# A change to a kernel

A Trainium2 kernel in raw Bass. Each change is traced through the code before it is run; then its result is given, and at the end why.

## The inputs

From the reference program:

~~~python
kernel_name = 'mk_xattn_ffn_d4_seqx_r4_2f8135'
~~~

The reference program's inputs, by name, type and shape:

~~~text
x: float32 [8, 112, 512]
ctx_2048: float32 [8, 375, 512]
mask_BxSx4224_bf0: bool [8, 112, 1056]
L0_xattn_wq: float32 [512, 512]
L0_xattn_wk: float32 [512, 512]
L0_xattn_wv: float32 [512, 512]
L0_xattn_wo: float32 [512, 512]
L0_ffn_w_gate: float32 [2048, 512]
L0_ffn_w_up: float32 [2048, 512]
L0_ffn_w_down: float32 [512, 2048]
L1_xattn_wq: float32 [512, 2048]
L1_xattn_wk: float32 [512, 512]
L1_xattn_wv: float32 [512, 512]
L1_xattn_wo: float32 [2048, 512]
L1_xattn_wk_ctx: float32 [512, 512]
L1_xattn_wv_ctx: float32 [512, 512]
L1_xattn_q_norm_w: float32 [128]
L1_xattn_k_norm_w: float32 [128]
L1_ffn_w_gate: float32 [2048, 512]
L1_ffn_w_up: float32 [2048, 512]
L1_ffn_w_down: float32 [512, 2048]
L2_xattn_Wq: float32 [512, 512]
L2_xattn_Wg: float32 [512, 512]
L2_xattn_bg: float32 [512]
L2_xattn_Wkv: float32 [1024, 512]
L2_xattn_Wo: float32 [512, 512]
L2_ffn_weight: float32 [512, 512]
L2_ffn_bias: float32 [512]
L3_xattn_wq: float32 [512, 512]
L3_xattn_bq: float32 [512]
L3_xattn_wkv: float32 [1024, 512]
L3_xattn_bkv: float32 [1024]
L3_xattn_wp: float32 [512, 512]
L3_xattn_bp: float32 [512]
L3_ffn_gate_cp: float32 [8134]
L3_ffn_up_cp: float32 [8134]
L3_ffn_down_cp: float32 [8134]
~~~

## The kernel

This version passes the check below. Parts that the changes do not touch are left out, as marked.

~~~python
from contextlib import ExitStack
import concourse.bass as bass
from concourse import mybir
F32 = mybir.dt.float32
BF16 = mybir.dt.bfloat16
ALU = mybir.AluOpType
ACT = mybir.ActivationFunctionType
AX = mybir.AxisListType.X
RADD = bass.bass_isa.ReduceOp.add
P = 128
NB, T, D = 8, 112, 512
S, SP, NS = 375, 125, 3
KT = D // P
SK = S + T
F = 2048
FT, FC = F // P, F // 512
HD, NH, NG = 128, 16, 4
HW = 32
# ... lines 19 to 22 left out
KEYS = [(0, SP), (SP, SP), (2 * SP, SP), (S, T)]
class Ring:
    def __init__(self, filled, drained, banks, order):
        self.sem_filled, self.sem_drained = filled, drained
        slot = {n: banks[j % len(banks)][0] for j, (n, _) in enumerate(order)}
        self.bank = {n: banks[j % len(banks)][1] for j, (n, _) in enumerate(order)}
        self.count, self.before, last = {}, {}, {}
        for i in range(NB + max(lag for _, lag in order)):
            for n, lag in order:
                if 0 <= i - lag < NB:
                    self.before[i - lag, n] = last.get(slot[n])
                    self.count[i - lag, n] = last[slot[n]] = len(self.count) + 1
    def wait_filled(self, eng, b, n):
        eng.wait_ge(self.sem_filled, self.count[b, n])
    def wait_drained(self, eng, b, n):
        eng.wait_ge(self.sem_drained, self.count[b, n])
    def wait_free(self, eng, b, n):
        if self.before[b, n] is not None:
            eng.wait_ge(self.sem_drained, self.before[b, n])
class Chain:
    def __init__(self, sem):
        self.eng, self.sem, self.n = None, sem, 0
# ... lines 45 to 51 left out
class Area:
    def __init__(self, region, at=0):
        self.region, self.at = region, at
    def get(self, n, /, rows=P, dt=F32, **dims):
        words = n if dt is F32 else (n + 1) // 2
        assert self.at + words <= self.region.shape[1], (self.at + words, self.region.shape)
        v = self.region[0:rows, self.at:self.at + words]
        self.at += words
        if dt is not F32:
            v = v.bitcast(dt)
        if dims:
            names = " ".join(dims)
            v = v.rearrange(f"p ({names}) -> p {names}", **dims)
        return v
def transposes(pe, pieces, idn):
    for dst, src in pieces:
        k = src.shape[0]
        ins = pe.transpose(dst, src, idn[0:k, 0:k])
    return ins
def product(pe, dst, pairs):
    for k, (lhs, rhs) in enumerate(pairs):
        ins = pe.matmul(dst, lhs, rhs, start=k == 0, stop=k == len(pairs) - 1)
    return ins
def build(nc, io, out, upto=8):
    with ExitStack() as ctx:
        def sb(name, shape, dt=F32):
            return ctx.enter_context(nc.sbuf_tensor(name, shape, dt))
        def dram(name, shape, dt=F32):
            return nc.dram_tensor(name, shape, dt, kind="Internal").ap()
        sems = {}
        def sem(name):
# ... lines 83 to 89 stand in the diff
        WK = sb("WK", [P, 11264])
        small = sb("small", [P, 3200 // 4])
        xr = X[0:T, :].rearrange("p (b d) -> p b d", b=NB)
        sm = Area(small)
        ident = sm.get(P)
        identb = sm.get(P, dt=BF16)
        ones = sm.get(P)
        neghalf = sm.get(4)
        knw = sm.get(1)
        bk3 = sm.get(KT)
        headmask = sm.get(4)
        wsum = sm.get(32, m=8, c=4)
        wtot = sm.get(16, m=8, c=2)
# ... lines 103 to 107 left out
        tok = sm.get(64)
        blockmask = sm.get(P)
        d_k1 = dram("d_k1", [P, NB, NG * S])
        d_v1 = dram("d_v1", [SP, NB, NS * D])
        d_kv2 = dram("d_kv2", [P, NB, KT * 132])
        d_k3 = dram("d_k3", [P, NB, KT * S])
        d_v3 = dram("d_v3", [SP, NB, NS * D])
# ... lines 115 to 119 left out
        def rings(stage, a_banks, a_order, d_banks, d_order, o_banks=None, o_order=None):
            def ring(tag, banks, order):
                return Ring(sem(f"{stage}_{tag}_filled"), sem(f"{stage}_{tag}_drained"),
                            [(i, bank[i]) for i in banks], order)
            rs = [ring("act", a_banks, a_order), ring("dve", d_banks, d_order)]
            if o_order:
                rs.append(ring("out", o_banks, o_order))
            return rs
# ... lines 128 to 130 left out
        dve_chain, pool_chain = Chain(sem("dve_step")), Chain(sem("pool_step"))
# ... lines 132 to 156 left out
        def add_to_x(dve, ring, b, scale=None):
            ring.wait_filled(dve, b, "y")
            y = ring.bank["y"][0:T, :]
            if scale is None:
                ins = dve.tensor_tensor(xr[:, b, :], y, xr[:, b, :], ALU.add)
            else:
                ins = dve.scalar_tensor_tensor(xr[:, b, :], y, scale, xr[:, b, :], ALU.mult, ALU.add)
            ins.then_inc(ring.sem_drained, 1)
        def iterations(lags):
            for i in range(NB + lags - 1):
                yield [i - lag if 0 <= i - lag < NB else None for lag in range(lags)]
# ... lines 168 to 181 left out
        def context_part():
# ... lines 183 to 199 left out
            a_order, d_order, steps = [], [], []
# ... lines 201 to 236 left out
            def store(sp, b):
                for ring, g, name, dst, src in (
# ... lines 239 to 243 left out
                    ring.wait_drained(sp, b, g)
                    sp.dma_start(dst, src.rearrange("p a e -> p (a e)")).then_inc(sem(name), 16)
            def pe(pe):
                for b in range(NB):
                    pe.wait_ge(sem(f"context_ctxT{b % 2}"), 16 * (b // 2 + 1))
                    for name in steps:
# ... lines 250 to 255 left out
                        ring = dve_ring if kind in ("k2", "v3", "kv") else act_ring
                        dst = ring.bank[name]
                        if kind in ("k1", "v1", "k2", "v2", "v3"):
                            w = dict(k1=wk1, v1=wv1, k2=wkv2[:, :, 0:D], v2=wkv2[:, :, D:2 * D],
                                     v3=wkv3[:, :, D:2 * D])[kind]
                            ring.wait_free(pe, b, name)
                            ins = product(pe, dst[0:SP, :], [(ctxT[:, b % 2, kt, j * SP:(j + 1) * SP], w[:, kt, :])
                                                             for kt in range(KT)])
                        elif kind == "T":
                            pe.wait_ge(sem("context_kn"), NS * b + j + 1)
                            ring.wait_free(pe, b, name)
                            ins = transposes(pe, [(dst[:, g * SP:(g + 1) * SP], kn[:, g * P:(g + 1) * P])
                                                  for g in range(NG)], ident)
                        elif kind == "k3":
                            ring.wait_free(pe, b, name)
                            ins = product(pe, dst[:, 0:S], [(wkv3[:, kt, j * P:(j + 1) * P], ctxT[:, b % 2, kt, :])
                                                            for kt in range(KT)])
                        else:
# ... lines 274 to 276 left out
                            ring.wait_free(pe, b, name)
# ... lines 278 to 283 left out
                        ins.then_inc(ring.sem_filled, 1)
            def act(act):
                act.wait_ge(sem("context_small"), 16 * 7)
                act.copy(identb, ident).then_inc(sem("context_identb"), 1)
                for b in range(NB):
                    for name, _ in a_order:
# ... lines 290 to 314 left out
                        ins.then_inc(act_ring.sem_drained, 1)
                        if kind == "v2":
# ... lines 317 to 320 left out
                            act.activation(ex, low, ACT.Exp).then_inc(sem("context_exp"), 1)
# ... lines 322 to 329 left out
            def dve(dve):
                link = dve_chain.on(dve)
                dve.wait_ge(sem("context_small"), 16 * 7)
                for b in range(NB):
                    for s in range(NS):
# ... lines 335 to 350 left out
                        dve.scalar_tensor_tensor(fk[:, s, :], k2, 0.0, ex, ALU.max, ALU.add
                                                 ).then_inc(dve_ring.sem_drained, 1)
# ... lines 353 to 355 left out
                        dve.tensor_tensor(v3o[:, s, :], dve_ring.bank[f"v3_{s}"][0:SP, :], bv3, ALU.add
                                          ).then_inc(dve_ring.sem_drained, 1)
                    for a in range(2):
# ... lines 359 to 366 left out
                        ins.then_inc(dve_ring.sem_drained, 1)
                    if b < 6:
                        dve.wait_ge(sem("context_abs"), b + 1)
                        dve.tensor_reduce(wtot[:, b, 0:1], wsum[:, b, :], AX, ALU.add).then_inc(sem("context_sum"), 1)
# ... lines 371 to 416 left out
        def weights_part():
# ... lines 418 to 490 left out
            def act(act):
# ... lines 492 to 495 left out
                def ways(i):
                    if i >= 2:
                        act.wait_ge(sem("spline_w_ready"), last_group(i - 2) + 1)
                    for j in range(4):
                        ins = act.activation(u[:, i % 2, 0, j * P:(j + 1) * P], way, ACT.Relu,
                                             bias=knot[:, i // 16, 4 * (i % 16) + j:4 * (i % 16) + j + 1])
# ... lines 502 to 584 left out
        def attention0(stage, n):
# ... lines 586 to 590 left out
            qT, kT = A.get(KT * T, kt=KT, t=T), A.get(KT * T, kt=KT, t=T)
# ... lines 592 to 594 left out
            prob = A.get(SK, rows=T)
            probT = A.get(4 * T, i=4, t=T)
            o = A.get(D, rows=T)
            oT = A.get(KT * T, kt=KT, t=T)
            nmax, total, inv = tok[0:T, 0:1], tok[0:T, 2:4], tok[0:T, 4:5]
            scale = float(D) ** -0.5
# ... lines 601 to 675 left out
            def act(act):
# ... lines 677 to 681 left out
                for b0, b1, b2 in iterations(3):
# ... lines 683 to 687 left out
                    if b1 is not None:
# ... lines 689 to 691 left out
                        act.activation(prob, act_ring.bank["s"][0:T, 0:SK], ACT.Exp, bias=nmax, scale=scale,
                                       accum_out=total[:, b1 % 2:b1 % 2 + 1]).then_inc(act_ring.sem_drained, 1)
# ... lines 694 to 733 left out
        def ternary_ffn(stage, n, m0, qb, silu, hadamard):
# ... lines 735 to 739 left out
            xi = A.get(D, rows=T, dt=BF16)
            xiT = A.get(KT * T, dt=BF16, kt=KT, t=T)
# ... lines 742 to 752 left out
            amax, cx, rx = tok[0:T, 0:2], tok[0:T, 2:6], tok[0:T, 6:7]
# ... lines 754 to 759 left out
            both = [g for c in range(FC) for g in ([gates[c], hT_g[c]] if hadamard else [gates[c], hiTs[c]])]
# ... lines 761 to 948 left out
        def attention1(stage, n):
            wq = Area(R1).get(WF, kt=KT, f=F)
            kT = Area(R1, 8192).get(NG * SK, g=NG, k=SK)
# ... lines 952 to 960 left out
            qT = A.get(2 * 4 * T, s=2, h=4, t=T)
            ctxV = A.get(NS * D, rows=SP, n=NS, e=D)
            vnew = A.get(D, rows=T)
            prob = A.get(3 * SK, rows=T, s=3, k=SK)
            probT = A.get(2 * 4 * T, s=2, i=4, t=T)
            o = A.get(D, rows=T)
            oT = A.get(FT * T, ft=FT, t=T)
# ... lines 968 to 973 left out
            nmax = tok[0:T, 20:23]
            total = tok[0:T, 24:32].rearrange("p (s h) -> p s h", s=2)
            inv = tok[0:T, 32:36]
            mx = tok[0:T, 36:39]
# ... lines 978 to 989 left out
            steps = [("kn", 0), ("vn", 0), ("q", 0), ("y", 0), ("kT", 0), ("qT", 0)] + sum(heads, [])
# ... lines 991 to 997 left out
            act_order, pt_order, out_order = [], [], []
            for kind, j in steps:
                lag = lag_of.get(kind, 1)
# ... lines 1001 to 1008 left out
            act_ring, pt_ring, out_ring = rings(stage, range(4), act_order, range(4, 6), pt_order,
# ... lines 1010 to 1054 left out
                            pe.wait_ge(sem(f"{stage}_rotated"), 5 * b + (1 if kind == "kT" else 2 + j))
# ... lines 1056 to 1103 left out
            def act(act):
                x_ready(act, n)
                for i in range(NB + 2):
                    for kind, j in steps:
# ... lines 1108 to 1121 left out
                        elif kind == "s":
                            act.wait_ge(sem(f"{stage}_max"), NH * b + j + 1)
                            act.activation(prob[:, j % 3, :], src[0:T, 0:SK], ACT.Exp, bias=nmax[:, j % 3:j % 3 + 1],
                                           scale=rq[:, (j // 4) % 2, j % 4:j % 4 + 1],
                                           accum_out=total[:, (j // 4) % 2, j % 4:j % 4 + 1]
                                           ).then_inc(act_ring.sem_drained, 1)
                        else:
                            dst = dict(kT=kT[:, :, S:SK], qT=qT[:, j % 2], oT=oT[:, 4 * j:4 * j + 4, :], xnT=xnT)[kind]
                            act.copy(dst, src[:, 0:4 * T].rearrange("p (h t) -> p h t", h=4)
                                     ).then_inc(act_ring.sem_drained, 1)
            def dve(dve):
# ... lines 1133 to 1147 left out
                def rotate(b, name, k, c, s):
                    act_ring.wait_drained(dve, b, name)
                    dve.tensor_reduce(ss, four(sq), AX, ALU.add).then_inc(sem(f"{stage}_squares"), 1)
# ... lines 1151 to 1164 left out
                for i in range(NB + 2):
                    for kind, j in steps:
# ... lines 1167 to 1173 left out
                        elif kind == "s":
# ... lines 1175 to 1177 left out
                            dve.tensor_tensor(nmax[:, j % 3:j % 3 + 1], m, rq[:, (j // 4) % 2, j % 4:j % 4 + 1],
                                              ALU.mult).then_inc(sem(f"{stage}_max"), 1)
                        elif kind == "pT":
                            pt_ring.wait_filled(dve, b, f"pT{j}")
# ... lines 1182 to 1184 left out
                            dve.tensor_copy(probT[0:T, j % 2, NS, :], src[0:T, NS * T:4 * T]
                                            ).then_inc(pt_ring.sem_drained, 1)
                        elif kind == "o" and j % 4 == 3:
# ... lines 1188 to 1190 left out
                            out_ring.wait_filled(dve, b, f"o{g}")
                            if 4 * b + g:
                                k = 4 * b + g - 1
                                act_ring.wait_filled(dve, k // 4, f"oT{k % 4}")
                            dve.tensor_tensor(four(o), out_ring.bank[f"o{g}"][0:T, :].rearrange("p (h e) -> p h e", h=4),
                                              inv.unsqueeze(2).to_broadcast([T, 4, P]), ALU.mult
                                              ).then_inc(out_ring.sem_drained, 1)
# ... lines 1198 to 1221 left out
        def attention2(stage, n):
# ... lines 1223 to 1235 left out
            oT = A.get(KT * T, kt=KT, t=T)
# ... lines 1237 to 1252 left out
            def pe(pe):
                x_ready(pe, n)
                pe.wait_ge(sem(f"{stage}_weights"), 48)
                for b0, b1, b2, b3 in iterations(4):
# ... lines 1257 to 1261 left out
                    if b2 is not None:
                        dve_ring.wait_drained(pe, b2, "q")
                        act_ring.wait_free(pe, b2, "fqT")
                        transposes(pe, [(act_ring.bank["fqT"][:, kt * T:(kt + 1) * T], fq[:, kt * P:(kt + 1) * P])
                                        for kt in range(KT)], ident).then_inc(act_ring.sem_filled, 1)
# ... lines 1267 to 1279 left out
                    if b3 is not None:
                        pe.wait_ge(sem(f"{stage}_o"), b3 + 1)
                        act_ring.wait_free(pe, b3, "oT")
                        transposes(pe, [(act_ring.bank["oT"][:, kt * T:(kt + 1) * T], o[:, kt * P:(kt + 1) * P])
                                        for kt in range(KT)], ident).then_inc(act_ring.sem_filled, 1)
                    if b0 is not None:
                        pe.wait_ge(sem(f"{stage}_xn"), b0 + 1)
                        act_ring.wait_free(pe, b0, "xnT")
                        transposes(pe, [(act_ring.bank["xnT"][:, kt * T:(kt + 1) * T], xn[:, kt * P:(kt + 1) * P])
                                        for kt in range(KT)], ident).then_inc(act_ring.sem_filled, 1)
                    if b3 is not None:
                        act_ring.wait_drained(pe, b3, "oT")
# ... lines 1292 to 1294 left out
            def act(act):
                x_ready(act, n)
                def drain(b, g, dst):
                    act_ring.wait_filled(act, b, g)
                    act.copy(dst, act_ring.bank[g][:, 0:KT * T].rearrange("p (m t) -> p m t", m=KT)
                             ).then_inc(act_ring.sem_drained, 1)
                for b0, b1, b2, b3 in iterations(4):
                    if b1 is not None:
                        act.wait_ge(sem(f"{stage}_low"), b1 + 1)
                        act.activation(ex, low, ACT.Exp).then_inc(sem(f"{stage}_exp"), 1)
                    if b2 is not None:
                        drain(b2, "fqT", fqT)
                    if b1 is not None:
# ... lines 1308 to 1310 left out
                        act.activation(gate[:, b1 % 2, :], gl, ACT.Tanh, scale=0.5).then_inc(sem(f"{stage}_gate"), 1)
                    if b3 is not None:
                        drain(b3, "oT", oT)
                    if b0 is not None:
                        drain(b0, "xnT", xnT)
            def dve(dve):
# ... lines 1317 to 1320 left out
                for b0, b1, b2, b3 in iterations(4):
# ... lines 1322 to 1331 left out
                    if b1 is not None:
# ... lines 1333 to 1335 left out
                        dve.scalar_tensor_tensor(fq, q, 0.0, ex, ALU.max, ALU.add).then_inc(dve_ring.sem_drained, 1)
# ... lines 1337 to 1339 left out
                        dve.tensor_tensor(gl, dve_ring.bank["g"][0:T, :], bg, ALU.add
                                          ).then_inc(dve_ring.sem_drained, 1)
                    if b2 is not None:
                        for a in range(2):
                            dve_ring.wait_filled(dve, b2, f"a{a}")
                            both = dve_ring.bank[f"a{a}"][0:T, 0:264].rearrange("p (c e) -> p c e", c=2)
# ... lines 1346 to 1348 left out
                            if a == 0:
                                if b2:
                                    act_ring.wait_filled(dve, b2 - 1, "oT")
                            for c in range(2):
                                ins = dve.tensor_tensor(
                                    o[:, (2 * a + c) * P:(2 * a + c + 1) * P].rearrange("p (h e) -> p h e", h=4),
                                    both[:, c, 0:P].rearrange("p (h e) -> p h e", h=4),
                                    za[:, c, :].unsqueeze(2).to_broadcast([T, 4, HW]), ALU.mult)
                            ins.then_inc(dve_ring.sem_drained, 1)
# ... lines 1358 to 1369 left out
        def ternary_layer(stage, n):
            w = Area(R1, 6144).get(KT * D, kt=KT, e=D)
            A = Area(WK)
            xn = A.get(D, rows=T)
            xnT = A.get(2 * KT * T, s=2, kt=KT, t=T)
            bias = A.get(D, rows=T)
            t = A.get(D, rows=T)
            act_ring, dve_ring = rings(stage, range(4), [("xnT", 0)], range(4, 8), [("y", 1)])
            updates.append(dve_ring)
            def load(sp):
                sp.dma_start(w.rearrange("p a b -> p (a b)"), d_w2).then_inc(sem(f"{stage}_weights"), 16)
            def sync(sp):
                x_ready(sp, n)
                sp.dma_start(bias, io.bias2.to_broadcast([T, D])).then_inc(sem(f"{stage}_bias"), 16)
            def pe(pe):
                x_ready(pe, n)
                pe.wait_ge(sem(f"{stage}_weights"), 16)
                for b0, b1 in iterations(2):
                    if b0 is not None:
                        pe.wait_ge(sem(f"{stage}_xn"), b0 + 1)
                        act_ring.wait_free(pe, b0, "xnT")
                        transposes(pe, [(act_ring.bank["xnT"][:, kt * T:(kt + 1) * T], xn[:, kt * P:(kt + 1) * P])
                                        for kt in range(KT)], ident).then_inc(act_ring.sem_filled, 1)
                    if b1 is not None:
                        act_ring.wait_drained(pe, b1, "xnT")
                        dve_ring.wait_free(pe, b1, "y")
                        product(pe, dve_ring.bank["y"][0:T, :], [(xnT[:, b1 % 2, kt, :], w[:, kt, :]) for kt in range(KT)]
                                ).then_inc(dve_ring.sem_filled, 1)
            def act(act):
                x_ready(act, n)
                for b in range(NB):
# ... lines 1401 to 1403 left out
                    act.copy(xnT[:, b % 2], act_ring.bank["xnT"][:, 0:KT * T].rearrange("p (m t) -> p m t", m=KT)
                             ).then_inc(act_ring.sem_drained, 1)
            def dve(dve):
# ... lines 1407 to 1410 left out
                for b0, b1 in iterations(2):
# ... lines 1412 to 1415 left out
                        if b0 + 1 < NB:
                            ln_stats(dve, link, n, b0 + 1)
                    if b1 is not None:
                        link(dve.tensor_tensor(xr[:, b1, :], xr[:, b1, :], bias, ALU.add))
                        add_to_x(dve, dve_ring, b1, ws[0:T, 6:7])
            def pool(pool):
                x_ready(pool, n)
                link = pool_chain.on(pool)
                for b in range(NB):
                    ln_power(pool, link, n, b)
            return dict(load=load, sync=sync, pe=pe, act=act, dve=dve, pool=pool)
        def attention3(stage, n):
# ... lines 1428 to 1472 stand in the diff
                    sp.dma_start(w.rearrange("p a b -> p (a b)"), d_wi[i]).then_inc(sem(f"{stage}_weights"), 16)
                    sp.dma_start(s, d_ws[i]).then_inc(sem(f"{stage}_weights"), 16)
            def sync(sp, load_next):
                x_ready(sp, n)
                sp.dma_start(bq, io.bq3.to_broadcast([T, D])).then_inc(sem(f"{stage}_bias"), 16)
# ... lines 1478 to 1488 stand in the diff
                        load_next(sp, b - 1)
            def pe(pe):
                x_ready(pe, n)
                pe.wait_ge(sem(f"{stage}_weights"), 64)
                for i in range(NB + 2):
                    for kind, j, lag in steps:
# ... lines 1495 to 1544 stand in the diff
            def act(act):
                x_ready(act, n)
# ... lines 1547 to 1571 stand in the diff
                ln_stats(dve, link, n, 0)
                dve.wait_ge(sem(f"{stage}_bias"), 32)
                def scale_of(v, c):
                    link(dve.tensor_reduce(am, v, AX, ALU.max, apply_absolute_value=True))
                    link(dve.tensor_scalar(c, am, 1.0 / 127.0, 1e-8, ALU.mult, ALU.max))
                    link(dve.reciprocal(rr, c))
                    link(dve.tensor_scalar(v, v, rr, MAGIC, ALU.mult, ALU.add))
                for i in range(NB + 2):
                    for kind, j, lag in steps:
                        b = i - lag
                        if not 0 <= b < NB:
                            continue
                        if kind == "q":
                            out_ring.wait_filled(dve, b, "q")
                            link(dve.scalar_tensor_tensor(yb, out_ring.bank["q"][0:T, :], cx[:, b % 2:b % 2 + 1], sq,
# ... lines 1587 to 1612 stand in the diff
                            scale_of(xn, cx[:, b % 2:b % 2 + 1])
# ... lines 1614 to 1620 stand in the diff
                                ln_stats(dve, link, n, b + 1)
                        elif kind == "y":
                            out_ring.wait_filled(dve, b, "y")
                            link(dve.tensor_tensor(xr[:, b, :], xr[:, b, :], bp, ALU.add))
                            link(dve.scalar_tensor_tensor(yb, out_ring.bank["y"][0:T, :], co[:, b % 2:b % 2 + 1], sp_,
                                                          ALU.mult, ALU.mult))
                            dve.tensor_tensor(xr[:, b, :], xr[:, b, :], yb, ALU.add).then_inc(out_ring.sem_drained, 1)
            def pool(pool):
                x_ready(pool, n)
                link = pool_chain.on(pool)
                for b in range(NB):
                    ln_power(pool, link, n, b)
            return dict(load=load, sync=sync, pe=pe, act=act, dve=dve, pool=pool)
        def spline_ffn(stage, n):
            W = Area(R0)
            wg, wu = (W.get(WF, kt=KT, f=F) for _ in range(2))
            wd = W.get(WF, ft=FT, e=D)
            A = Area(WK)
# ... lines 1639 to 1645 left out
            act_ring, dve_ring = rings(stage, range(4), order + [("xnT", 0)],
                                       range(4, 8), [(f"u{c}", 1) for c in range(FC)] + [("y", 2)])
            updates.append(dve_ring)
# ... lines 1649 to 1651 left out
            def pe(pe):
                x_ready(pe, n)
                pe.wait_ge(sem(f"{stage}_weights"), 48)
                for b0, b1, b2 in iterations(3):
                    for c in range(FC):
                        if b1 is not None:
                            act_ring.wait_drained(pe, b1, "xnT")
                            for w, ring, g in ((wg, act_ring, f"g{c}"), (wu, dve_ring, f"u{c}")):
                                ring.wait_free(pe, b1, g)
                                product(pe, ring.bank[g][0:T, :],
                                        [(xnT[:, kt, :], w[:, kt, c * 512:(c + 1) * 512]) for kt in range(KT)]
                                        ).then_inc(ring.sem_filled, 1)
                        if b2 is not None:
                            dve_ring.wait_drained(pe, b2, f"u{FC - 1}")
                            act_ring.wait_free(pe, b2, f"h{c}")
                            transposes(pe, [(act_ring.bank[f"h{c}"][:, j * T:(j + 1) * T],
                                             h[:, (4 * c + j) * P:(4 * c + j + 1) * P]) for j in range(4)], ident
                                       ).then_inc(act_ring.sem_filled, 1)
                    if b0 is not None:
                        pe.wait_ge(sem(f"{stage}_xn"), b0 + 1)
                        act_ring.wait_free(pe, b0, "xnT")
                        transposes(pe, [(act_ring.bank["xnT"][:, kt * T:(kt + 1) * T], xn[:, kt * P:(kt + 1) * P])
                                        for kt in range(KT)], ident).then_inc(act_ring.sem_filled, 1)
                    if b2 is not None:
                        act_ring.wait_drained(pe, b2, f"h{FC - 1}")
                        dve_ring.wait_free(pe, b2, "y")
                        product(pe, dve_ring.bank["y"][0:T, :], [(hT[:, ft, :], wd[:, ft, :]) for ft in range(FT)]
                                ).then_inc(dve_ring.sem_filled, 1)
            def act(act):
                x_ready(act, n)
                def drain(b, g, dst):
                    act_ring.wait_filled(act, b, g)
                    act.copy(dst, act_ring.bank[g][:, 0:4 * T].rearrange("p (j t) -> p j t", j=4)
                             ).then_inc(act_ring.sem_drained, 1)
                for b0, b1, b2 in iterations(3):
                    for c in range(FC):
                        if b1 is not None:
# ... lines 1689 to 1693 left out
                            act.copy(gc[:, c % 2, :], src)
                            act.activation(th[:, c % 2, :], src, ACT.Tanh, scale=0.5
                                           ).then_inc(act_ring.sem_drained, 1)
# ... lines 1697 to 1700 left out
            def dve(dve):
# ... lines 1702 to 1704 left out
                for b0, b1, b2 in iterations(3):
# ... lines 1706 to 1711 left out
                    if b1 is not None:
                        for c in range(FC):
# ... lines 1714 to 1720 left out
                            dve.tensor_tensor(piece, dve_ring.bank[f"u{c}"][0:T, :], piece, ALU.mult
                                              ).then_inc(dve_ring.sem_drained, 1)
# ... lines 1723 to 1822 left out
def kernel(**inputs):
# ... lines 1824 to 1845 left out
    a = dict(
# ... lines 1847 to 1862 left out
        ident=np.eye(P, dtype=f32), ones=np.ones((P, P), f32),
# ... lines 1864 to 1875 left out
~~~

## The check

Each version is built for the chip and then run in the instruction-level simulator with its race detector on. The run must end, and the outputs must be finite and agree with the reference within bounds. A version can fail by a data race, a semaphore race, a deadlock, NaN or inf, wrong values, a read of memory that it has not written, or a refusal by the build. The simulator fills memory that was never written with NaN and refuses most reads of bytes that still belong to an earlier tile.

## Change 1, to the kernel above

~~~diff
--- before.py
+++ after.py
@@ -83,7 +83,8 @@
             if name not in sems:
                 sems[name] = ctx.enter_context(nc.semaphore(name))
             return sems[name]
-        bank = [ctx.enter_context(nc.psum_tensor(f"bank{i}", [P, 512], F32)) for i in range(8)]
+        psum = ctx.enter_context(nc.psum_tensor("psum", [P, 8 * 512], F32))
+        bank = [psum[:, i * 512:(i + 1) * 512] for i in range(8)]
         X = sb("X", [P, NB * D])
         R0 = sb("R0", [P, 24576])
         R1 = sb("R1", [P, 12288])
@@ -1428,45 +1429,49 @@
             W = Area(R1, 8192)
             wq, wp = (W.get(KT * D, dt=BF16, kt=KT, e=D) for _ in range(2))
             sq, sp_ = W.get(D, rows=T), W.get(D, rows=T)
+            V = [Area(R1, a * NS * D).get(NS * D, rows=SP, n=NS, e=D) for a in range(2)]
+            qT = Area(R1, 2 * NS * D).get(2 * KT * T, s=2, c=KT, t=T)
             A = Area(WK)
             xn = A.get(D, rows=T)
             xi = A.get(D, rows=T, dt=BF16)
             xiT = A.get(KT * T, dt=BF16, kt=KT, t=T)
             kT = A.get(2 * KT * S, s=2, kt=KT, k=S)
-            V = [Area(R1, a * NS * D).get(NS * D, rows=SP, n=NS, e=D) for a in range(2)]
             q = A.get(D, rows=T)
-            qT = A.get(2 * KT * T, s=2, kt=KT, t=T)
-            prob = A.get(3 * S, rows=T, s=3, k=S)
-            probT = A.get(2 * NS * T, rows=SP, s=2, i=NS, t=T)
+            prob = A.get(6 * S, rows=T, s=3, j=2, k=S)
+            probT = A.get(4 * NS * T, rows=SP, s=2, j=2, i=NS, t=T)
+            oT = A.get(KT * T, c=KT, t=T)
             o = A.get(D, rows=T)
             oi = A.get(D, rows=T, dt=BF16)
             oiT = A.get(KT * T, dt=BF16, kt=KT, t=T)
             bq, bp, yb = A.get(D, rows=T), A.get(D, rows=T), A.get(D, rows=T)
             scale = float(HW) ** -0.5
-            nmax = tok[0:T, 0:3]
-            total = tok[0:T, 4:20], tok[0:T, 48:64]
-            inv = tok[0:T, 20:36]
-            mx, am, rr = tok[0:T, 44:47], tok[0:T, 37:38], tok[0:T, 38:39]
-            cx, co = tok[0:T, 40:42], tok[0:T, 42:44]
+            nmax = tok[0:T, 0:6].rearrange("p (s j) -> p s j", s=3)
+            mx = tok[0:T, 6:10].rearrange("p (s j) -> p s j", s=2)
+            total = tok[0:T, 10:26], tok[0:T, 26:42]
+            inv = tok[0:T, 42:58]
+            am, rr = tok[0:T, 58:59], tok[0:T, 59:60]
+            cx, co = tok[0:T, 60:62], tok[0:T, 62:64]
+            NPAIR = NH // 2
             steps = []
-            for h in range(NH):
-                steps.append(("s", h, 1))
-                steps.append(("pT", h - 2, 1) if h >= 2 else ("pT", NH + h - 2, 2))
-                steps.append(("o", h - 3, 1) if h >= 3 else ("o", NH + h - 3, 2))
-                steps += {4: [("oi", 0, 2)], 6: [("oiT", 0, 2), ("norm", 0, 0)], 7: [("xi", 0, 0)], 8: [("y", 0, 2)],
-                          10: [("xiT", 0, 0)], 11: [("q", 0, 0)], 13: [("qT", 0, 0)]}.get(h, [])
-            act_order, pt_order, out_order = [], [], []
+            for p in range(NPAIR):
+                steps.append(("s", p, 1))
+                if p == 3:
+                    steps.append(("ot", 0, 2))
+                steps.append(("pT", p - 2, 1) if p >= 2 else ("pT", NPAIR + p - 2, 2))
+                steps.append(("o", p - 3, 1) if p >= 3 else ("o", NPAIR + p - 3, 2))
+                steps += {1: [("norm", 0, 0)], 2: [("xi", 0, 0)], 3: [("xiT", 0, 0), ("oi", 0, 2)], 4: [("q", 0, 0)],
+                          5: [("oiT", 0, 2)], 6: [("qT", 0, 0), ("y", 0, 2)]}.get(p, [])
+            even_order, odd_order, out_order = [], [], []
             for kind, j, lag in steps:
-                if kind in ("oiT", "qT", "s", "xiT"):
-                    act_order.append((kind + str(j), lag))
-                elif kind == "pT":
-                    pt_order.append((f"pT{j}", lag))
-                elif kind in ("q", "y"):
+                if kind == "pT":
+                    even_order.append((f"pT{2 * j}", lag))
+                    odd_order.append((f"pT{2 * j + 1}", lag))
+                elif kind in ("xiT", "oiT", "qT"):
+                    odd_order.append((kind, lag))
+                elif kind in ("ot", "q", "y"):
                     out_order.append((kind, lag))
-                elif kind == "o" and j == NH - 1:
-                    out_order.append(("o", lag))
-            act_ring, pt_ring, out_ring = rings(stage, range(4), act_order, range(4, 6), pt_order,
-                                                (6, 7, 7), out_order)
+            s_ring, even_ring = rings(stage, range(4), [(f"s{h}", 1) for h in range(NH)], (4,), even_order)
+            odd_ring, o_ring, out_ring = rings(f"{stage}b", (5,), odd_order, (6,), [("o", 2)], (7,), out_order)
             updates.append(out_ring)
             def load(sp):
                 for i, (w, s) in enumerate(((wq, sq), (wp, sp_))):
@@ -1478,11 +1483,11 @@
                 sp.dma_start(bp, io.bp3.to_broadcast([T, D])).then_inc(sem(f"{stage}_bias"), 16)
                 for b in range(NB):
                     if b >= 2:
-                        act_ring.wait_filled(sp, b - 2, f"s{NH - 1}")
+                        s_ring.wait_filled(sp, b - 2, f"s{NH - 1}")
                     sp.dma_start(kT[:, b % 2], d_k3[:, b].rearrange("p (c k) -> p c k", c=KT)
                                  ).then_inc(sem(f"{stage}_ctxK{b % 2}"), 16)
                     if b >= 2:
-                        out_ring.wait_filled(sp, b - 2, "o")
+                        o_ring.wait_filled(sp, b - 2, "o")
                     sp.dma_start(V[b % 2], d_v3[:, b].rearrange("p (n e) -> p n e", n=NS)
                                  ).then_inc(sem(f"{stage}_ctxV{b % 2}"), 16)
                     if 1 <= b <= 3:
@@ -1495,50 +1500,63 @@
                         b = i - lag
                         if not 0 <= b < NB:
                             continue
-                        name = kind + str(j)
                         if kind == "q":
-                            act_ring.wait_drained(pe, b, "xiT0")
+                            odd_ring.wait_drained(pe, b, "xiT")
                             out_ring.wait_free(pe, b, "q")
                             product(pe, out_ring.bank["q"][0:T, :], [(xiT[:, kt, :], wq[:, kt, :]) for kt in range(KT)]
                                     ).then_inc(out_ring.sem_filled, 1)
                         elif kind == "qT":
                             out_ring.wait_drained(pe, b, "q")
-                            act_ring.wait_free(pe, b, name)
-                            transposes(pe, [(act_ring.bank[name][:, kt * T:(kt + 1) * T], q[:, kt * P:(kt + 1) * P])
-                                            for kt in range(KT)], ident).then_inc(act_ring.sem_filled, 1)
+                            odd_ring.wait_free(pe, b, "qT")
+                            transposes(pe, [(odd_ring.bank["qT"][:, kt * T:(kt + 1) * T], q[:, kt * P:(kt + 1) * P])
+                                            for kt in range(KT)], ident).then_inc(odd_ring.sem_filled, 1)
                         elif kind in ("oiT", "xiT"):
                             pe.wait_ge(sem(f"{stage}_{kind[:-1]}"), b + 1)
-                            act_ring.wait_free(pe, b, name)
-                            dst = act_ring.bank[name][:, :].bitcast(BF16)
+                            odd_ring.wait_free(pe, b, kind)
+                            dst = odd_ring.bank[kind][:, :].bitcast(BF16)
                             src = oi if kind == "oiT" else xi
                             transposes(pe, [(dst[:, kt * T:(kt + 1) * T], src[:, kt * P:(kt + 1) * P])
-                                            for kt in range(KT)], identb).then_inc(act_ring.sem_filled, 1)
+                                            for kt in range(KT)], identb).then_inc(odd_ring.sem_filled, 1)
                         elif kind == "s":
                             if j == 0:
                                 pe.wait_ge(sem(f"{stage}_ctxK{b % 2}"), 16 * (b // 2 + 1))
-                                act_ring.wait_drained(pe, b, "qT0")
-                            act_ring.wait_free(pe, b, name)
-                            rows = slice(j % 4 * HW, j % 4 * HW + HW)
-                            product(pe, act_ring.bank[name][0:T, 0:S], [(qT[rows, b % 2, j // 4, :],
-                                                                             kT[rows, b % 2, j // 4, :])]
-                                    ).then_inc(act_ring.sem_filled, 1)
+                                odd_ring.wait_drained(pe, b, "qT")
+                            for h in (2 * j, 2 * j + 1):
+                                s_ring.wait_free(pe, b, f"s{h}")
+                                rows = slice(h % 4 * HW, (h % 4 + 1) * HW)
+                                product(pe, s_ring.bank[f"s{h}"][0:T, 0:S],
+                                        [(qT[rows, b % 2, h // 4, :], kT[rows, b % 2, h // 4, :])]
+                                        ).then_inc(s_ring.sem_filled, 1)
                         elif kind == "pT":
-                            act_ring.wait_drained(pe, b, f"s{j}")
-                            pt_ring.wait_free(pe, b, name)
-                            transposes(pe, [(pt_ring.bank[name][0:SP, t * T:(t + 1) * T],
-                                             prob[:, (NH * b + j) % 3, t * SP:(t + 1) * SP]) for t in range(NS)], ident
-                                       ).then_inc(pt_ring.sem_filled, 1)
+                            for a, ring in enumerate((even_ring, odd_ring)):
+                                h = 2 * j + a
+                                s_ring.wait_drained(pe, b, f"s{h}")
+                                ring.wait_free(pe, b, f"pT{h}")
+                                transposes(pe, [(ring.bank[f"pT{h}"][0:SP, t * T:(t + 1) * T],
+                                                 prob[:, (NPAIR * b + j) % 3, a, t * SP:(t + 1) * SP])
+                                                for t in range(NS)], ident).then_inc(ring.sem_filled, 1)
                         elif kind == "o":
                             if j == 0:
                                 pe.wait_ge(sem(f"{stage}_ctxV{b % 2}"), 16 * (b // 2 + 1))
-                                out_ring.wait_free(pe, b, "o")
-                            pt_ring.wait_drained(pe, b, f"pT{j}")
-                            ins = product(pe, out_ring.bank["o"][0:T, j * HW:(j + 1) * HW],
-                                          [(probT[:, j % 2, t, :], V[b % 2][:, t, j * HW:(j + 1) * HW]) for t in range(NS)])
-                            if j == NH - 1:
-                                ins.then_inc(out_ring.sem_filled, 1)
+                                o_ring.wait_free(pe, b, "o")
+                            even_ring.wait_drained(pe, b, f"pT{2 * j}")
+                            odd_ring.wait_drained(pe, b, f"pT{2 * j + 1}")
+                            for t in range(NS):
+                                for a in range(2):
+                                    h = 2 * j + a
+                                    ins = pe.matmul(o_ring.bank["o"][h % 4 * HW:(h % 4 + 1) * HW,
+                                                                     h // 4 * T:(h // 4 + 1) * T],
+                                                    V[b % 2][:, t, h * HW:(h + 1) * HW], probT[:, j % 2, a, t, :],
+                                                    start=t == 0, stop=t == NS - 1)
+                            if j == NPAIR - 1:
+                                ins.then_inc(o_ring.sem_filled, 1)
+                        elif kind == "ot":
+                            o_ring.wait_drained(pe, b, "o")
+                            out_ring.wait_free(pe, b, "ot")
+                            transposes(pe, [(out_ring.bank["ot"][0:T, c * P:(c + 1) * P], oT[:, c, :])
+                                            for c in range(KT)], ident).then_inc(out_ring.sem_filled, 1)
                         elif kind == "y":
-                            act_ring.wait_drained(pe, b, "oiT0")
+                            odd_ring.wait_drained(pe, b, "oiT")
                             out_ring.wait_free(pe, b, "y")
                             product(pe, out_ring.bank["y"][0:T, :], [(oiT[:, kt, :], wp[:, kt, :]) for kt in range(KT)]
                                     ).then_inc(out_ring.sem_filled, 1)
@@ -1547,25 +1565,36 @@
                 for i in range(NB + 2):
                     for kind, j, lag in steps:
                         b = i - lag
-                        name = kind + str(j)
-                        if not 0 <= b < NB or name not in act_ring.bank:
+                        if not 0 <= b < NB:
                             continue
-                        act_ring.wait_filled(act, b, name)
-                        src = act_ring.bank[name]
                         if kind == "s":
-                            act.wait_ge(sem(f"{stage}_max"), NH * b + j + 1)
+                            k = (NPAIR * b + j) % 3
+                            act.wait_ge(sem(f"{stage}_max"), NPAIR * b + j + 1)
                             if j == 0 and b >= 2:
                                 act.wait_ge(sem(f"{stage}_inverse"), b - 1)
-                            k = (NH * b + j) % 3
-                            act.activation(prob[:, k, :], src[0:T, 0:S], ACT.Exp, bias=nmax[:, k:k + 1],
-                                           scale=scale, accum_out=total[b % 2][:, j:j + 1]
-                                           ).then_inc(act_ring.sem_drained, 1)
-                        else:
-                            if kind == "qT":
-                                dst, src = qT[:, b % 2], src[:, 0:4 * T]
-                            else:
-                                dst, src = (oiT if kind == "oiT" else xiT), src[:, :].bitcast(BF16)[:, 0:4 * T]
-                            act.copy(dst, src.rearrange("p (h t) -> p h t", h=4)).then_inc(act_ring.sem_drained, 1)
+                            for a in range(2):
+                                h = 2 * j + a
+                                s_ring.wait_filled(act, b, f"s{h}")
+                                act.activation(prob[:, k, a, :], s_ring.bank[f"s{h}"][0:T, 0:S], ACT.Exp,
+                                               bias=nmax[:, k, a:a + 1], scale=scale, accum_out=total[b % 2][:, h:h + 1]
+                                               ).then_inc(s_ring.sem_drained, 1)
+                        elif kind == "pT":
+                            h = 2 * j + 1
+                            odd_ring.wait_filled(act, b, f"pT{h}")
+                            act.copy(probT[:, j % 2, 1], odd_ring.bank[f"pT{h}"][0:SP, 0:NS * T]
+                                     .rearrange("p (i t) -> p i t", i=NS)).then_inc(odd_ring.sem_drained, 1)
+                        elif kind == "o" and j == NPAIR - 1:
+                            o_ring.wait_filled(act, b, "o")
+                            act.copy(oT, o_ring.bank["o"][:, 0:KT * T].rearrange("p (c t) -> p c t", c=KT)
+                                     ).then_inc(o_ring.sem_drained, 1)
+                        elif kind == "qT":
+                            odd_ring.wait_filled(act, b, "qT")
+                            act.copy(qT[:, b % 2], odd_ring.bank["qT"][:, 0:KT * T].rearrange("p (c t) -> p c t", c=KT)
+                                     ).then_inc(odd_ring.sem_drained, 1)
+                        elif kind in ("oiT", "xiT"):
+                            odd_ring.wait_filled(act, b, kind)
+                            act.copy(oiT if kind == "oiT" else xiT, odd_ring.bank[kind][:, :].bitcast(BF16)[:, 0:4 * T]
+                                     .rearrange("p (h t) -> p h t", h=4)).then_inc(odd_ring.sem_drained, 1)
             def dve(dve):
                 x_ready(dve, n)
                 link = dve_chain.on(dve)
@@ -1587,26 +1616,27 @@
                                                           ALU.mult, ALU.mult))
                             dve.tensor_tensor(q, yb, bq, ALU.add).then_inc(out_ring.sem_drained, 1)
                         elif kind == "s":
-                            act_ring.wait_filled(dve, b, f"s{j}")
-                            k = (NH * b + j) % 3
-                            m = mx[:, k:k + 1]
-                            link(dve.tensor_reduce(m, act_ring.bank[f"s{j}"][0:T, 0:S], AX, ALU.max, negate=True))
-                            dve.tensor_scalar(nmax[:, k:k + 1], m, scale, None, ALU.mult
+                            s_ring.wait_filled(dve, b, f"s{2 * j + 1}")
+                            k = (NPAIR * b + j) % 3
+                            both = psum[0:T, 2 * j % 4 * 512:(2 * j % 4 + 2) * 512].rearrange("p (j k) -> p j k", j=2)
+                            link(dve.tensor_reduce(mx[:, j % 2, :], both[:, :, 0:S], AX, ALU.max, negate=True))
+                            dve.tensor_scalar(nmax[:, k, :], mx[:, j % 2, :], scale, None, ALU.mult
                                               ).then_inc(sem(f"{stage}_max"), 1)
                         elif kind == "pT":
-                            pt_ring.wait_filled(dve, b, f"pT{j}")
-                            dve.tensor_copy(probT[:, j % 2], pt_ring.bank[f"pT{j}"][0:SP, 0:NS * T]
-                                            .rearrange("p (i t) -> p i t", i=NS)).then_inc(pt_ring.sem_drained, 1)
-                        elif kind == "o" and j == NH - 1:
-                            act_ring.wait_drained(dve, b, f"s{j}")
+                            h = 2 * j
+                            even_ring.wait_filled(dve, b, f"pT{h}")
+                            dve.tensor_copy(probT[:, j % 2, 0], even_ring.bank[f"pT{h}"][0:SP, 0:NS * T]
+                                            .rearrange("p (i t) -> p i t", i=NS)).then_inc(even_ring.sem_drained, 1)
+                        elif kind == "ot":
+                            s_ring.wait_drained(dve, b, f"s{NH - 1}")
                             dve.reciprocal(inv, total[b % 2]).then_inc(sem(f"{stage}_inverse"), 1)
                             dve.wait_ge(sem(f"{stage}_inverse"), b + 1)
-                            out_ring.wait_filled(dve, b, "o")
+                            out_ring.wait_filled(dve, b, "ot")
                             dve.tensor_tensor(o.rearrange("p (h e) -> p h e", h=NH),
-                                              out_ring.bank["o"][0:T, :].rearrange("p (h e) -> p h e", h=NH),
+                                              out_ring.bank["ot"][0:T, :].rearrange("p (h e) -> p h e", h=NH),
                                               inv.unsqueeze(2).to_broadcast([T, NH, HW]), ALU.mult
                                               ).then_inc(out_ring.sem_drained, 1)
-                            out_ring.wait_drained(dve, b, "o")
+                            out_ring.wait_drained(dve, b, "ot")
                             scale_of(o, co[:, b % 2:b % 2 + 1])
                         elif kind == "norm":
                             link(ln_apply(dve, n, b, xn))
@@ -1614,7 +1644,7 @@
                         elif kind in ("oi", "xi"):
                             v, vi = (o, oi) if kind == "oi" else (xn, xi)
                             if b:
-                                act_ring.wait_filled(dve, b - 1, f"{kind}T0")
+                                odd_ring.wait_filled(dve, b - 1, f"{kind}T")
                             dve.tensor_scalar(vi, v, -MAGIC, 127.0, ALU.add, ALU.min
                                               ).then_inc(sem(f"{stage}_{kind}"), 1)
                             if kind == "xi" and b + 1 < NB:
~~~

### Trace

1. Hunks in order.
 - PSUM: eight `bank{i}` tensors become one `psum` [128, 4096], with `bank[i]` a 512-column slice.
 - attention3 layout: `V` moves up; `qT` goes to R1 at word 3072; `prob` becomes 3×2×375, `probT` 2×2×3×112; `oT` is new; `tok` columns are re-cut.
 - Steps: head pairs, with a new `ot` step. Rings: s on banks 0-3, even pT on 4, odd pT plus xiT/oiT/qT on 5, o on 6, ot/q/y on 7.
 - sync: the waits use `s_ring` and `o_ring`.
 - PE: `o` is produced transposed into 32-partition strips, then `ot` transposes it back.
 - ACT: drains odd pT, `o`, and the bank 5 pieces.
 - DVE: one reduce over two banks, even pT, `ot`, and the renamed wait for `oi`/`xi`.

2. Is `psum` legal and equivalent? 4096 fp32 is 16 KiB per partition, all eight banks. Each slice starts on a 2 KiB boundary, so each `bank[i]` is one bank. Slices are sliced and bitcast again, as `Area.get` already does with a sliced region. Every matmul output stays inside one slice: 448, 375 and 512 columns at most.

3. Space in WK (11264 words): xn 512, xi 256, xiT 224, kT 3000, q 512, prob 2250, probT 1344, oT 448, o 512, oi 256, oiT 224, and three of 512. The running sum is 768, 992, 3992, 4504, 6754, 8098, 8546, 9058, 9314, 9538, 11074. That is 760 bytes per partition under the limit.
 R1: V covers 0..3072, qT 3072..3968, and the weights 8192..11264. The previous stage's `w` sits at 6144..8192. No printed buffer meets qT during this stage; older users of R1 are partly left out.

4. `tok`: nmax 0:6, mx 6:10, totals 10:26 and 26:42, inv 42:58, am 58, rr 59, cx 60:62, co 62:64. These are disjoint and exactly 64 columns.

5. Ring order. Steps run: s0 pT6(lag 2) o5; s1 pT7 o6 norm; s2 pT0 o7 xi; s3 ot pT1 o0 xiT oi; s4 pT2 o1 q; s5 pT3 o2 oiT; s6 pT4 o3 qT y; s7 pT5 o4. The order lists are filled from the same `steps`, and PE, ACT and DVE all walk it. Head s{h} has count 16b+h+1 and bank h%4. In a pair, PE increments twice and ACT drains twice, so counts match. In bank 7 the order is ot, q, y, all drained by DVE in that order. Bank 5 is drained by ACT only, bank 4 by DVE only.

6. Can DVE reduce a bank still being written? It waits for `s{2 * j + 1}`, the second of two matmuls. The skill's TensorE page says that matmuls complete in program order, so both are in. For j=0, `both` covers columns 0..1024, banks 0 and 1; for j=1 banks 2 and 3; for j=7, 14%4=2, banks 2 and 3. Input [112,2,375] reduces over X into [112,2]. ACT reads those banks only after `max` reaches 8b+j+1, so DVE and ACT do not meet there. PE refills them after `wait_free`, which needs ACT's drains from pair j-2.

7. Slot reuse. `prob` has three pair slots: ACT writes pair p after s is filled, and PE issued pT(p-3) in step p-1, before s(p). `nmax` slot k is rewritten after s(p) is filled, which needs pair p-2 drained, hence p-3 read. `probT[j%2]`: pT(j) is issued in step j+2 and o(j-2) in step j+1. At the wrap, pT0 precedes o7 in step 2, but o7 uses slot 1 and pT0 slot 0; o6 was in step 1. pT1 comes in step 3, after o7. All are ordered by a filled wait.

8. Are the `o` matmuls arithmetically right? lhsT is V [125,32] and rhs is probT [125,112], giving [32,112] at partitions 32(h%4), columns 112(h//4). Head 15 lands at partitions 96..127, columns 336..448. All 128×448 words are written before ACT copies. `ot` turns oT[:, c, :] into columns 128c.., so head 4c+r, element e sits at 32h+e, which is the view DVE multiplies by `inv`.

9. Do the two interleaved accumulation groups destroy each other? For j=0 the sequence is t0 h0 start, t0 h1 start, t1 h0, t1 h1, t2 h0, t2 h1, with the same columns and bank. The skill's PSUM page gives the zero region as the bank times the 32-partition quadrants written, and groups in different quadrants of a bank as independent. h0 is quadrant 0 and h1 quadrant 1; for odd j they are 2 and 3. h1's start leaves h0's bits set. A later head in quadrant 0 (h4) clears bits, not the finished data of h0. Overlap in time is also allowed: different column tiles may share a bank, and K=125 is one row tile.

10. Row tiles in `s`: heads 2j and 2j+1 use different row strips but different banks, and bank h%4 always goes with strip h%4.

11. Bank 6 reuse: o0 of batch b comes in step 3 of i=b+1, and waits for batch b-1's drain. ACT does that drain at o7 in step 2. The sole `sem_filled` increment sits on the last matmul, after every earlier one. `oT` for batch b is written after o_filled(b), issued after `ot` of b-1.

12. Could the single banks deadlock? Step 3: PE issues s3, then `ot` waits for ACT's o copy in step 2. ACT reaches it after s2 and pT0, both issued by PE already. DVE reaches `ot` after s3, already issued. PE's pT1 then needs pT0 drained, done by DVE and ACT in step 2. q waits for xiT drained (ACT step 3) and ot drained (DVE step 3). oiT waits for `oi` from DVE step 3; qT waits for q drained in step 4; y for oiT drained and q drained. Every wait points backward in the step list, so no cycle appears, including at i=0 and i=9.

13. Totals: ACT at j=0, b≥2 waits `inverse` ≥ b-1, reached in iteration b, step 3; ACT is in iteration b+1. DVE reads total after s15 is drained. The wait for `inverse` ≥ b+1 precedes use of `inv`.

14. Remaining moves: kT reload waits s15 of b-2; V reload waits `o_ring` o of b-2, covering all reads of V[b%2]. `qT[:, b % 2]` is written after the qT transpose is filled, later than s7 of b-2 on PE. `oi`/`xi` wait the previous transpose through `odd_ring`. `x_ready` and `updates` handling is left out; `out_ring` still holds `y`.

15. Weighing: no ordering, space, or index fault was found. The riskiest new access is the pair of open groups in bank 6, closed by `h % 4 * HW`, which puts them in separate quadrants. What remains open is whether the builder accepts the multi-bank tensor and a 32-row output at partition 96; the stated hardware rules allow both. The forecast is a pass.

Verdict before the run: it passes the check (chance of passing: 83 in 100).

### Result

The version passed the check. It also gave the right result on a Trainium2 chip.

## Why change 1 passed

A near version failed with a data race:

~~~text
RaceCondition: Single-core race (core 0)
WRITE(small) without proper synchronization with prior op READ(small) which is DVE instruction #2264, but this WRITE is only synchronized with DVE instructions through #2263.
Prior Instruction I-17860 : DVE TensorScalarPtr wait:S[dve_step]>=787 out=[dt.float32@small_set+419:[[800, 112], [1, 2]]] in=[dt.float32@small_set+425:[[800, 112], [1, 2]], 0.1767766952966369] op0=AluOpType.mult reverse0=False op1=AluOpType.bypass reverse1=False apply_transpose=False is_tensor_scalar_addr=False is_scalar_tensor_tensor=False is_tensor_tensor_scan=False negate_second_output=False  update:S[att3_max]++1
[cut]
~~~

From that version to this one:

~~~diff
--- before.py
+++ after.py
@@ -1447,9 +1447,9 @@
             scale = float(HW) ** -0.5
             nmax = tok[0:T, 0:6].rearrange("p (s j) -> p s j", s=3)
-            mx = tok[0:T, 6:8]
-            total = tok[0:T, 8:24], tok[0:T, 24:40]
-            inv = tok[0:T, 40:56]
-            am, rr = tok[0:T, 56:57], tok[0:T, 57:58]
-            cx, co = tok[0:T, 58:60], tok[0:T, 60:62]
+            mx = tok[0:T, 6:10].rearrange("p (s j) -> p s j", s=2)
+            total = tok[0:T, 10:26], tok[0:T, 26:42]
+            inv = tok[0:T, 42:58]
+            am, rr = tok[0:T, 58:59], tok[0:T, 59:60]
+            cx, co = tok[0:T, 60:62], tok[0:T, 62:64]
             NPAIR = NH // 2
             steps = []
@@ -1620,6 +1620,6 @@
                             k = (NPAIR * b + j) % 3
                             both = psum[0:T, 2 * j % 4 * 512:(2 * j % 4 + 2) * 512].rearrange("p (j k) -> p j k", j=2)
-                            link(dve.tensor_reduce(mx, both[:, :, 0:S], AX, ALU.max, negate=True))
-                            dve.tensor_scalar(nmax[:, k, :], mx, scale, None, ALU.mult
+                            link(dve.tensor_reduce(mx[:, j % 2, :], both[:, :, 0:S], AX, ALU.max, negate=True))
+                            dve.tensor_scalar(nmax[:, k, :], mx[:, j % 2, :], scale, None, ALU.mult
                                               ).then_inc(sem(f"{stage}_max"), 1)
                         elif kind == "pT":
~~~

The place where this could most easily have broken is the scratch `mx` that carries the negated row maxima of a pair from `tensor_reduce` to `tensor_scalar`. The `link` on the reduce lets the scalar op read finished data. The scalar op itself increments only `{stage}_max`, for which DVE does not wait.

In the near version `mx` was one [112, 2] slot. The message names the READ: `TensorScalarPtr`, reading `small_set+425`, writing `+419`, updating `att3_max`. With `nmax` at `tok` column 0 and `mx` at 6, the gap of 6 fits k=0. The unprinted WRITE is likely the next pair's reduce into `mx`: it was ordered only through #2263, and the read is #2264. That pair's scores use the other two banks, so its `wait_filled` does not imply that this read is done.

Here `mx[:, j % 2, :]` is rewritten two pairs later. The printed waits order that: pair p+2 reuses pair p's banks, PE's `s_ring.wait_free` needs ACT's drains of pair p, and ACT first waits for `{stage}_max` to reach p's count, which p's `tensor_scalar` posts. `s_ring.wait_filled` passes this to DVE.

The deciding rule, that a DVE write needs synchronization covering an earlier DVE read of the same bytes, comes from the message. The kernel before the change had three columns, `mx[:, k:k + 1]`.

The trace in hindsight. The forecast was right, but the place that the near run shows to matter was not traced. Step 4 checked only that `mx` is disjoint from its neighbours, and step 7 followed the reuse of `prob`, `nmax` and `probT` but not of `mx[:, j % 2, :]`. Its sentence on `nmax`, "needs pair p-2 drained", holds the fact that also closes `mx`. Step 15 chose the two open groups in bank 6 as the riskiest access.

The WK sum of 11074 words, 760 bytes under the limit, recounts.

The result settles the two doubts left in step 15, the multi-bank `psum` and the 32-row output at partition 96: the build took both, and the chip result was right. Step 14 left `x_ready` unseen.

To carry over. When a change makes a scratch operand shared by successive pairs, check that the next write of each slot is ordered after the last read of it, on the same DVE queue too. A `link` on the producer does not cover the consumer's read.
